# A change to a kernel

A Trainium2 kernel in raw Bass. Each change is traced through the code before it is run; then its result is given, and at the end why.

## The inputs

From the reference program:

~~~python
kernel_name = 'mk_prb_d1_jaxref_r8_e9d5bd'
_drawn_inputs = setup_inputs
def setup_inputs(seed: int=0):
    np.random.seed(seed)
    _w = jnp.asarray
    def _L0_attn_setup():
        import jax, jax.numpy as jnp
        import numpy as np
        EMB, KDIM, B, S = (128, 64, 8, 256)
        key = jax.random.key(seed)
        kx, kq, kk, kv1, kv2 = jax.random.split(key, 5)
        def xavier(k, shape):
            fan_in, fan_out = shape
            lim = (6.0 / (fan_in + fan_out)) ** 0.5
            return jax.random.uniform(k, shape, jnp.float32, -lim, lim)
        return {'x': jax.random.normal(kx, (B, S, EMB), jnp.float32), 'w_q': xavier(kq, (EMB, KDIM)), 'w_k': xavier(kk, (EMB, KDIM)), 'w_v1': xavier(kv1, (EMB, KDIM)), 'w_v2': xavier(kv2, (KDIM, EMB))}
    _L0_attn_in = _L0_attn_setup()
    def _L0_ffn_setup():
        import jax, jax.numpy as jnp
        import numpy as np
        E = 16
        H = 128
        F = 256
        TOP_K = 1
        B, S = (2, 128)
        key = jax.random.key(seed)
        ks = jax.random.split(key, 7)
        s = 0.02
        return {'hidden_states': jax.random.normal(ks[0], (B, S, H), jnp.float32), 'w_router': jax.random.normal(ks[1], (E, H), jnp.float32) * s, 'gate_up_proj': jax.random.normal(ks[2], (E, H, 2 * F), jnp.float32) * s, 'down_proj': jax.random.normal(ks[3], (E, F, H), jnp.float32) * s, 'w_gate': jax.random.normal(ks[4], (F, H), jnp.float32) * s, 'w_up': jax.random.normal(ks[5], (F, H), jnp.float32) * s, 'w_down': jax.random.normal(ks[6], (H, F), jnp.float32) * s}
    _L0_ffn_in = _L0_ffn_setup()
    _d = {'L0_attn_x': _L0_attn_in['x'], 'L0_attn_w_q': _L0_attn_in['w_q'], 'L0_attn_w_k': _L0_attn_in['w_k'], 'L0_attn_w_v1': _L0_attn_in['w_v1'], 'L0_attn_w_v2': _L0_attn_in['w_v2'], 'L0_ffn_w_router': _L0_ffn_in['w_router'], 'L0_ffn_gate_up_proj': _L0_ffn_in['gate_up_proj'], 'L0_ffn_down_proj': _L0_ffn_in['down_proj'], 'L0_ffn_w_gate': _L0_ffn_in['w_gate'], 'L0_ffn_w_up': _L0_ffn_in['w_up'], 'L0_ffn_w_down': _L0_ffn_in['w_down']}
    _x0 = _d['L0_attn_x']
    _d['L0_attn_x'] = jax.random.normal(jax.random.fold_in(jax.random.key(seed), 1), (4, 1024, 128), dtype=_x0.dtype)
    del _x0
    return _d
def setup_inputs(seed=0):
    import zlib
    import numpy as np
    out = dict(_drawn_inputs(seed))
    spreads = {}
    factors = {'L0_ffn_w_router': 8.0,
     'L0_ffn_gate_up_proj': 8.0,
     'L0_ffn_down_proj': 8.0,
     'L0_ffn_w_gate': 6.961,
     'L0_ffn_w_up': 6.905,
     'L0_ffn_w_down': 6.879}
    for name, (base, spread) in spreads.items():
        noise = np.random.default_rng([zlib.crc32(name.encode()), seed]).standard_normal(out[name].shape)
        drawn = base * np.exp(spread * noise) if base else spread * noise
        out[name] = jnp.asarray(drawn.astype(out[name].dtype))
    for name, factor in factors.items():
        out[name] = (out[name] * factor).astype(out[name].dtype)
    return out
~~~

## The kernel

This version passes the check below. Parts that the changes do not touch are left out, as marked.

~~~python
from contextlib import ExitStack
import numpy as np
import concourse.bass as bass
import concourse.mybir as mybir
from concourse.alu_op_type import AluOpType as ALU
ACT = mybir.ActivationFunctionType
AX = mybir.AxisListType
F32 = mybir.dt.float32
F32R = mybir.dt.float32r
BF16 = mybir.dt.bfloat16
I32 = mybir.dt.int32
U32 = mybir.dt.uint32
U16 = mybir.dt.uint16
P = 128
GT = 4
GC = GT * P
# ... lines 17 to 19 left out
def build(nc, x, w_small, w_gate_up, w_down, scratch, out):
    B, S, EMB = x.shape
    NT = B * S // P
    NG = NT // GT
    BT = S // P
    BG = BT // GT
    NE, FE = w_down.shape[1], w_down.shape[2]
    KD = 64
    FC = FE // P
    NS = scratch.shape[0] // P
    NP = NS // 2
    ROW = P + 1
    VR = P + NE
    EB = NE // B
    assert NP % 6 == 0 and NE == 1 << CODE and EMB == P and BG == 2 and FC == 2 and w_gate_up.shape[2] == GC
# ... lines 35 to 42 left out
    with ExitStack() as ctx:
# ... lines 44 to 49 left out
        def sb(name, shape, dt=F32):
            t = nc.alloc_sbuf_tensor_at(name, shape, dt, offset=top[0])
            top[0] += size(shape, dt)
            return t
        def overlay(start, parts):
            got = []
            for name, shape, dt in parts:
                got.append(nc.alloc_sbuf_tensor_at(name, shape, dt, offset=start))
                start += size(shape, dt)
            return got, start
        res = sb("res", [P, NT, P])
        rows = sb("rows", [P, NT, ROW])
        qk_all = sb("qk_all", [P, NT * P])
        vr_all = sb("vr_all", [P, NT, VR])
        weh = sb("weh", [P, NE, 2 * FE], F32R)
        we_raw = nc.alloc_sbuf_tensor_at("we_raw", [P, NE, 2 * FE], F32, offset=top[0])
        wel = sb("wel", [P, NE, 2 * FE], F32R)
        wed = sb("wed", [P, NE, FE])
        identf = sb("identf", [P, P])
        identb = sb("identb", [P, P], BF16)
        causal = sb("causal", [P, P], BF16)
# ... lines 71 to 85 stand in the diff
        blank = sb("blank", [P, ROW])
        xe = [sb(f"xe{q}", [P, 2, ROW]) for q in range(2)]
        q_raw = sb("q_raw", [P, S])
        q_hl = sb("q_hl", [P, S], F32R)
        k_raw = sb("k_raw", [P, S])
        k_hi, k_lo = sb("k_hi", [P, S], F32R), sb("k_lo", [P, S], F32R)
        negmax, den, rden = sb("negmax", [P, BT]), sb("den", [P, BT]), sb("rden", [P, BT])
        att_start = top[0]
        ws_raw = sb("ws_raw", [P, WS])
        wsh = sb("wsh", [P, DOWN0 - QK0], F32R)
        wsl = sb("wsl", [P, DOWN0 - QK0], F32R)
        a, a_end = overlay(top[0], [(f"xn{u}", [P, GT, P], F32) for u in range(2)]
                           + [(f"xth{u}", [P, GC], F32R) for u in range(2)]
                           + [(f"xtl{u}", [P, GC], F32R) for u in range(2)]
                           + [(f"sg{c}", [P, GC], F32) for c in range(FC)]
                           + [(f"h{c}", [P, GC], F32) for c in range(FC)]
                           + [("hot_eq", [P, BT, NE], F32), ("hot_sel", [P, BT, NE], F32),
                              ("hot_first", [P, BT], F32), ("xt", [P, GC], F32)])
        (xn, xth, xtl, sg, h), (hot_eq, hot_sel, hot_first, xt) = [a[2 * n:2 * n + 2] for n in range(5)], a[10:]
# ... lines 105 to 114 stand in the diff
                           + [(f"eh{q}", [P, 2, FE], F32) for q in range(2)]
                           + [(f"eht{q}", [P, 2, FC, P], F32) for q in range(2)]
                           + [(f"y{q}", [P, 2, P], F32) for q in range(2)])
        xeh, xel, esg, eh, eht, y = [d[2 * n:2 * n + 2] for n in range(6)]
        assert max(a_end, b_end, d_end) <= nc.sbuf_usable_end, (a_end, b_end, d_end, nc.sbuf_usable_end)
        def psum(name, cols):
            return ctx.enter_context(nc.psum_tensor(name, [P, cols], F32))
        big = [psum(f"big{n}", 2 * GC) for n in range(2)]
        mid = [psum(f"mid{n}", GC) for n in range(2)]
        acc = [psum(f"acc{n}", GC) for n in range(2)]
        def sem(name, n=None):
            if n is None:
                return ctx.enter_context(nc.semaphore(name))
            return [ctx.enter_context(nc.semaphore(f"{name}{i}")) for i in range(n)]
        x_group_loaded = sem("x_group_loaded", 2)
        x_loaded, we_loaded, wed_loaded = sem("x_loaded", B), sem("we_loaded", B), sem("wed_loaded")
        ws_loaded = sem("ws_loaded")
        blanked, scratch_blank = sem("blanked"), sem("scratch_blank")
        const_made, const_step = sem("const_made"), sem("const_step")
        ws_split, ws_hi = sem("ws_split"), sem("ws_hi")
        v12_done, v12_kept = sem("v12_done"), sem("v12_kept")
        ln_step, var_ready, rstd_ready = sem("ln_step"), sem("var_ready"), sem("rstd_ready")
        xn_ready, rows_kept, xt_done = sem("xn_ready", 2), sem("rows_kept", 2), sem("xt_done", 2)
        xt_kept = sem("xt_kept", 2)
        xth_ready, xtl_ready = sem("xth_ready", 2), sem("xtl_ready", 2)
        vr_done, vr_kept = sem("vr_done", 2), sem("vr_kept", 2)
        qk_done, qk_kept = sem("qk_done", 2), sem("qk_kept", 2)
        gu_done, sg_ready, h_ready = sem("gu_done", 2), sem("sg_ready", 2), sem("h_ready", 2)
        ffn_done, shared_added = sem("ffn_done"), sem("shared_added", 2)
# ... lines 144 to 150 stand in the diff
        k_hi_ready, k_lo_ready = sem("k_hi_ready"), sem("k_lo_ready")
        s_done, max_ready, exp_done = sem("s_done"), sem("max_ready"), sem("exp_done")
        pt_done, pt_ready, pv_done = sem("pt_done"), sem("pt_ready"), sem("pv_done")
        rden_ready, att_added, out_written = sem("rden_ready"), sem("att_added", 2), sem("out_written")
        xe_loaded, ids_kept = sem("xe_loaded", 2), sem("ids_kept")
        xet_done, xeh_ready, xel_ready = sem("xet_done"), sem("xeh_ready"), sem("xel_ready")
        egu_done, esg_ready, eh_ready = sem("egu_done"), sem("esg_ready"), sem("eh_ready")
        eht_done, eht_ready = sem("eht_done"), sem("eht_ready")
        ey_done, y_ready, y_added = sem("ey_done"), sem("y_ready"), sem("y_added", 2)
        primed = [ffn_done, *xt_done, *rows_kept, *h_ready, *shared_added, *vr_kept, *qk_kept, s_done, k_lo_ready,
                  pv_done, pt_done, rden_ready, exp_done, pt_ready, *att_added]
# ... lines 162 to 165 left out
        def flat(ap):
            return ap.rearrange("p a b -> p (a b)")
        def spread(ap, n):
            return ap[:, :, None].to_broadcast([ap.shape[0], ap.shape[1], n])
        def repeat(ap, n):
            return ap[:, None, :].to_broadcast([ap.shape[0], n, ap.shape[1]])
        def phase_a(eng, step):
            step(0, True)
            with eng.Fori(1, B - 1) as b:
                step(b, True)
            step(B - 1, False)
        def phase_c(eng, first_half, second_half, routing=None):
# ... lines 178 to 180 left out
            with eng.Fori(1, B) as b:
                second_half(b - 1, b)
                first_half(b, False)
            second_half(B - 1, None)
        def phase_d(eng, step):
            for p in range(4):
                step(p, p % 2)
            with eng.Fori(0, (NP - 6) // 6) as i:
                for k in range(6):
                    step(6 * i + 4 + k, k % 2, True)
            for p in range(NP - 2, NP + 2):
                step(p, p % 2)
        def live(p, loop):
            return loop or 0 <= p < NP
        def used(p):
            return 1 if isinstance(p, int) and p == NP - 1 else 2
        @block.sync
        def _(sp):
# ... lines 199 to 208 left out
            for b in range(B):
                if b >= 2:
                    load_x(b)
                e = slice(b * EB, (b + 1) * EB)
                sp.dma_start(we_raw[:, e, :], w_gate_up[:, e, :]).then_inc(we_loaded[b], 16)
            sp.wait_ge(blanked, 2)
            sp.dma_start(scratch.rearrange("(t p) r -> p t r", p=P),
                         blank[:, None, :].to_broadcast([P, NS, ROW])).then_inc(scratch_blank, 16)
# ... lines 217 to 225 left out
            for u in range(2):
                sp.wait_ge(qk_kept[u], FIRST + 1)
            load_raw(0)
            for u in range(2):
                sp.wait_ge(qk_kept[u], FIRST + B)
# ... lines 231 to 233 left out
            with sp.Fori(1, B - 1) as b:
# ... lines 235 to 242 left out
            for g in range(BG):
                sp.wait_ge(att_added[g], FIRST + B - 1)
                store((B - 2) * BT + g * GT)
            for u in range(2):
                sp.wait_ge(row_sent[u], 16 * NT // 2)
# ... lines 248 to 251 left out
            def store_last(g):
                sp.wait_ge(att_added[g], FIRST + B)
                store((B - 1) * BT + g * GT)
# ... lines 255 to 262 left out
            with sp.Fori(2, NP // 2) as i:
# ... lines 264 to 269 left out
            sp.wait_ge(out_written, 16 * B * BG)
            sp.wait_ge(scratch_blank, 16)
            for q in range(2):
                sp.wait_ge(y_added[q], 16 * (NP - q))
        @block.gpsimd
        def _(pool):
            for s in primed:
                pool.sem_inc(s, FIRST)
            pool.memset(identf[:, :], 0.0).then_inc(const_step, 1)
            pool.memset(minus_half[:, :], -0.5).then_inc(const_made, 1)
            pool.wait_ge(const_step, 1)
            pool.affine_select(out=identf[:, :], in_=identf[:, :], compare_op=ALU.not_equal, fill=1.0, base=0,
                               pattern=[[-1, P]], channel_multiplier=1).then_inc(const_made, 1)
            def rsqrt(b, u):
                first_batch = isinstance(b, int) and b == 0
                t = slice(u * GT, (u + 1) * GT)
                if first_batch or u == 0:
                    pool.wait_ge(var_ready, u + 1 if first_batch else b + 2)
                pool.tensor_tensor(rstd[:, t], var[:, t], minus_half[:, :], ALU.pow).then_inc(rstd_ready, 1)
            pool.wait_ge(const_made, 2)
            rsqrt(0, 0)
            pool.memset(blank[:, 0:P], 0.0).then_inc(blanked, 1)
            pool.memset(pair_code[:, :], 0.0).then_inc(const_made, 1)
            pool.memset(blank[:, P:ROW].bitcast(I32), NO_TOKEN).then_inc(blanked, 1)
# ... lines 294 to 314 stand in the diff
            def scaled_rows(b, u):
                t = bass.ds((2 * b + u) * GT, GT)
                pool.wait_ge(score_ready, 2 * b + u + 1)
                pool.tensor_tensor(rows[:, t, 0:P], xn[u][:, :, :], spread(score[:, t], P), ALU.mult
                                   ).then_inc(rows_kept[u], 1)
            def weights_lo(b, k):
                e = EB * b + k
                pool.wait_ge(weh_ready, e + 1)
                pool.tensor_tensor(flat(wel[:, bass.ds(e, 1), :]), flat(we_raw[:, bass.ds(e, 1), :]),
                                   flat(weh[:, bass.ds(e, 1), :]).bitcast(F32), ALU.subtract
                                   ).then_inc(wel_ready, 1)
            def step(b, more):
                scaled_rows(b, 0)
                if more:
                    for u in range(2):
# ... lines 330 to 387 stand in the diff
                pool.wait_ge(rows_kept[u], FIRST + B)
            for t in range(NT):
                if t >= 2:
# ... lines 391 to 396 stand in the diff
                    pool.wait_ge(xe_loaded[load % 2], 16 * (load // 2 + 1))
                    pool.tensor_copy(ids[:, 2 * load:2 * load + 2], xe[load % 2][:, :, P].bitcast(U32)
                                     ).then_inc(ids_kept, 1)
                if p == 0:
                    pool.wait_ge(out_written, 16 * B * BG)
                if p >= 0:
                    pool.wait_ge(ids_kept, p + 1)
                    pool.wait_ge(y_ready, p + 1)
                    for t in range(2 * p, 2 * p + used(p)):
                        pool.indirect_dma_start(out_rows, bass.IndirectOffsetOnAxis(ap=ids[:, t:t + 1], axis=0),
                                                y[p % 2][:, t % 2, :], None, bounds_check=NT * P - 1,
                                                oob_is_err=False, compute_op=ALU.add
                                                ).then_inc(y_added[p % 2], 16)
        @block.vector
        def _(dve):
# ... lines 412 to 416 left out
            def statistics(b, tiles):
                if not (isinstance(b, int) and b == 0):
                    dve.wait_ge(rstd_ready, 2 * b)
                for t in tiles:
                    dve.bn_stats(stats[:, t, :], flat(res[:, bass.ds(b * BT + t, 1), :])
                                 ).then_inc(ln_step, 1)
            def statistics_2(b, u=None):
                t, n0 = ln_tiles(b, u)
                dve.wait_ge(ln_step, n0 + (BT if u is None else GT))
                dve.tensor_tensor(total[:, t], mean_e[:, t], mean_o[:, t], ALU.add).then_inc(ln_step, 1)
                dve.tensor_tensor(diff[:, t], mean_e[:, t], mean_o[:, t], ALU.subtract).then_inc(ln_step, 1)
                dve.tensor_tensor(m2[:, t], m2_e[:, t], m2_o[:, t], ALU.add).then_inc(ln_step, 1)
            def statistics_3(b, u=None):
# ... lines 430 to 433 left out
                dve.tensor_scalar(mean[:, t], total[:, t], 0.5, None, ALU.mult).then_inc(ln_step, 1)
                dve.tensor_tensor(sq[:, t], diff[:, t], diff[:, t], ALU.mult).then_inc(ln_step, 1)
            def statistics_4(b, u=None):
                t, n0 = ln_tiles(b, u)
                dve.wait_ge(ln_step, n0 + (BT if u is None else GT) + 5)
                dve.scalar_tensor_tensor(out=both[:, t], in0=sq[:, t], scalar=P / 4, in1=m2[:, t], op0=ALU.mult,
                                         op1=ALU.add).then_inc(ln_step, 1)
            def statistics_5(b, u=None):
                t, n0 = ln_tiles(b, u)
                dve.wait_ge(ln_step, n0 + (BT if u is None else GT) + 6)
                dve.tensor_scalar(var[:, t], both[:, t], 1.0 / P, EPS, ALU.mult, ALU.add).then_inc(var_ready, 1)
            def normalize(b, u):
# ... lines 446 to 449 left out
                for t in range(GT):
                    dve.tensor_scalar(xn[u][:, t, :], flat(res[:, bass.ds(t0 + t, 1), :]),
                                      mean[:, u * GT + t:u * GT + t + 1], rstd[:, u * GT + t:u * GT + t + 1],
                                      ALU.subtract, ALU.mult).then_inc(xn_ready[u], 1)
            def xt_lo(b, u):
                dve.wait_ge(xth_ready[u], b + 1)
                dve.tensor_tensor(xtl[u][:, :], xt[:, :], xth[u][:, :].bitcast(F32), ALU.subtract
                                  ).then_inc(xtl_ready[u], 1)
            def hidden(b, u, c):
# ... lines 459 to 461 left out
                dve.tensor_tensor(h[c][:, :], sg[c][:, :], big[c][:, GC:2 * GC], ALU.mult).then_inc(h_ready[c], 1)
            def add_shared(b, u):
                g = 2 * b + u
                dve.wait_ge(ffn_done, FIRST + g + 1)
                r = flat(res[:, bass.ds(g * GT, GT), :])
                dve.tensor_tensor(r, acc[u][:, :], r, ALU.add).then_inc(shared_added[u], 1)
            def top_logit(b, u):
                g = 2 * b + u
                dve.wait_ge(vr_kept[u], FIRST + 2 * b + 2)
                dve.tensor_reduce(highest[:, bass.ds(g * GT, GT)], vr_all[:, bass.ds(g * GT, GT), P:VR], AX.X,
                                  ALU.max).then_inc(top_ready, 1)
            def to_score(b, u):
                s = score[:, bass.ds((2 * b + u) * GT, GT)]
                dve.wait_ge(tanh_ready, 2 * b + u + 1)
                dve.tensor_scalar(s, s, 0.5, 0.5, ALU.mult, ALU.add).then_inc(score_ready, 1)
            def choose(b, part):
                t = bass.ds(b * BT, BT)
                eq, sel, first = hot_eq[:, :, :], hot_sel[:, :, :], hot_first[:, :]
                if part == 0:
                    dve.wait_ge(top_ready, 2 * b + 2)
                    dve.tensor_tensor(eq, vr_all[:, t, P:VR], spread(highest[:, t], NE), ALU.is_equal
                                      ).then_inc(hot_step, 1)
                if part == 1:
                    dve.wait_ge(hot_step, 3 * b + 1)
                    dve.tensor_tensor(sel, eq, repeat(lastf[:, :], BT), ALU.mult).then_inc(hot_step, 1)
                if part == 2:
                    dve.wait_ge(hot_step, 3 * b + 2)
# ... lines 489 to 496 stand in the diff
                for part in (statistics_2, statistics_3, statistics_4, statistics_5):
                    part(0, u)
            for u in range(2):
                group_statistics(u)
            normalize(0, 0)
            dve.wait_ge(ws_hi, 1)
            dve.tensor_tensor(wsl[:, :], ws_raw[:, QK0:DOWN0], wsh[:, :].bitcast(F32), ALU.subtract
                              ).then_inc(ws_split, 1)
            xt_lo(0, 0)
            dve.wait_ge(x_loaded[1], 16)
            dve.wait_ge(const_made, CONSTS)
            def step(b, more):
# ... lines 509 to 513 left out
                if more:
                    statistics(b + 1, range(BT // 2))
                hidden(b, 0, 0)
                if more:
# ... lines 518 to 521 left out
                if more:
                    statistics(b + 1, range(BT - 2, BT))
                    for part in (statistics_2, statistics_3, statistics_4, statistics_5):
                        part(b + 1)
                top_logit(b, 1)
                if not more:
# ... lines 528 to 531 left out
                if more:
# ... lines 533 to 536 left out
                if more:
                    xt_lo(b + 1, 0)
                choose(b, 2)
                if more:
# ... lines 541 to 545 left out
                if more:
                    normalize(b + 1, 1)
                if isinstance(b, int) and b == 0:
                    for n in range(2, B):
                        dve.wait_ge(x_loaded[n], 16)
            def split_q_lo(b, half):
                cols = slice(half * S // 2, (half + 1) * S // 2)
                dve.wait_ge(q_hi_ready, 2 * b + half + 1)
                dve.scalar_tensor_tensor(out=q_hl[KD:P, cols], in0=q_raw[KD:P, cols], scalar=float(KD) ** -0.5,
                                         in1=q_hl[KD:P, cols].bitcast(F32), op0=ALU.mult, op1=ALU.subtract
                                         ).then_inc(q_lo_ready, 1)
            def split_k(b, half):
                cols = slice(half * S // 2, (half + 1) * S // 2)
                dve.wait_ge(raw_ready, 64 * b + 64)
                dve.wait_ge(s_done, FIRST + b * BT)
                dve.tensor_copy(k_hi[:, cols], k_raw[:, cols]).then_inc(k_hi_ready, 1)
                dve.wait_ge(k_hi_ready, 2 * b + half + 1)
# ... lines 563 to 568 stand in the diff
                                  negate=True).then_inc(max_ready, 1)
            def sums(b):
                dve.wait_ge(exp_done, FIRST + b * BT + BT)
                for g in range(BG):
                    dve.wait_ge(att_added[g], FIRST + b)
                dve.reciprocal(rden[:, :], den[:, :]).then_inc(rden_ready, 1)
            def add_attention(b, g):
                dve.wait_ge(rden_ready, FIRST + b + 1)
                dve.wait_ge(pv_done, FIRST + b * STEPS + (STEPS if g else GT))
                for t in range(GT):
                    r = flat(res[:, bass.ds(b * BT + g * GT + t, 1), :])
                    last = dve.scalar_tensor_tensor(
                        out=r, in0=acc[g][:, t * P:(t + 1) * P], scalar=rden[:, g * GT + t:g * GT + t + 1],
                        in1=r, op0=ALU.mult, op1=ALU.add)
# ... lines 583 to 594 stand in the diff
                    add_attention(b - 1, 1)
            def second_half(b, following):
                sums(b)
                if following is None:
                    add_attention(b, 0)
                    return
                split_k(following, 0)
                split_q_lo(following, 0)
                add_attention(b, 0)
                row_max(following, 0)
                split_q_lo(following, 1)
                row_max(following, 1)
# ... lines 607 to 610 left out
            def step(p, q, loop=False):
                if live(p - 1, loop):
# ... lines 613 to 615 left out
                    dve.tensor_copy(eht[1 - q][:, 0:n, :, :].rearrange("p v c t -> p (v c t)"),
                                    mid[1][:, 0:n * FC * P]).then_inc(eht_ready, 1)
                if live(p, loop):
                    dve.wait_ge(esg_ready, p + 1)
                    n = used(p)
                    dve.tensor_tensor(eh[q][:, 0:n, :], esg[q][:, 0:n, :],
                                      big[q][:, :].rearrange("p (v f) -> p v f", v=2)[:, 0:n, FE:2 * FE],
                                      ALU.mult).then_inc(eh_ready, 1)
                if live(p + 2, loop):
                    rows_lo(p + 2, q)
            def rows_lo(p, q):
                dve.wait_ge(xeh_ready, p + 1)
                n = used(p)
                dve.tensor_tensor(flat(xel[q][:, 0:n, :]), mid[0][:, 0:n * P],
                                  flat(xeh[q][:, 0:n, :]).bitcast(F32), ALU.subtract).then_inc(xel_ready, 1)
            rows_lo(0, 0)
            add_attention(B - 1, 1)
# ... lines 633 to 635 left out
        def _(act):
            def keep_xt(b, u):
# ... lines 638 to 641 left out
                act.copy(xt[:, :], acc[u][:, :]).then_inc(xt_kept[u], 1)
                act.wait_ge(xt_kept[u], b + 1)
                act.wait_ge(gu_done[1], 2 * b + u - 1) if not (isinstance(b, int) and b == 0) else None
                act.copy(xth[u][:, :], xt[:, :]).then_inc(xth_ready[u], 1)
            def keep(b, u):
                g = 2 * b + u
                act.wait_ge(vr_done[u], b + 1)
                act.copy(vr_all[:, bass.ds(g * GT, GT - 1), :],
                         mid[0][:, 0:(GT - 1) * VR].rearrange("p (t n) -> p t n", n=VR)).then_inc(vr_kept[u], 1)
                act.copy(flat(vr_all[:, bass.ds(g * GT + GT - 1, 1), :]), acc[u][:, 0:VR]).then_inc(vr_kept[u], 1)
                act.wait_ge(qk_done[u], b + 1)
                act.copy(qk_all[:, bass.ds(g * GC, GC)], mid[1][:, :]).then_inc(qk_kept[u], 1)
# ... lines 654 to 662 left out
            def weights_hi(b, k):
                e = EB * b + k
                act.copy(flat(weh[:, bass.ds(e, 1), :]), flat(we_raw[:, bass.ds(e, 1), :])).then_inc(weh_ready, 1)
            def step(b, more):
# ... lines 667 to 671 left out
                if not more:
# ... lines 673 to 680 left out
                if more:
# ... lines 682 to 684 left out
                if more:
                    weights_hi(b, 3)
                if isinstance(b, int) and b == 0:
                    for n in range(1, B - 1):
                        act.wait_ge(we_loaded[n], 16)
            def split_q_hi(b, half):
# ... lines 691 to 693 left out
                act.mul(q_hl[:, cols], q_raw[:, cols], float(KD) ** -0.5).then_inc(q_hi_ready, 1)
            def load_table(function):
                act.activation(table_use[:, :], minus_half[:, 0:1], function)
            act.wait_ge(const_made, 1)
            load_table(ACT.Silu)
            act.wait_ge(ws_loaded, 16)
            act.copy(wsh[:, :], ws_raw[:, QK0:DOWN0]).then_inc(ws_hi, 1)
            act.wait_ge(v12_done, 1)
            act.copy(ws_raw[:, V10:V10 + P], mid[1][:, 0:P]).then_inc(v12_kept, 1)
# ... lines 703 to 711 left out
            def keep_pt(b, n):
                _, c0 = block_of(n)
                act.wait_ge(pt_done, FIRST + b * STEPS + n + 1)
                act.wait_ge(pv_done, FIRST + b * STEPS + max(n - 1, 0))
                act.copy(pt[n % 2][:, c0:GC], mid[n % 2][:, c0:GC]).then_inc(pt_ready, 1)
            def first_half(b, first):
                if first:
                    for i in range(2):
                        exp(b, i)
                    split_q_hi(0, 1)
                    exp(b, 2)
# ... lines 723 to 732 stand in the diff
                        exp(b, GT + n - 1)
                        keep_pt(b, n)
                    exp(b, BT - 1)
                    weights_hi(B - 1, EB - 1)
                else:
                    keep_pt(b, 0)
                    exp(b, BT - 2)
                    keep_pt(b, 1)
                    keep_pt(b, 2)
                    exp(b, BT - 1)
                    keep_pt(b, 3)
# ... lines 744 to 756 left out
            def step(p, q, loop=False):
                if live(p - 2, loop):
# ... lines 759 to 761 left out
                    act.copy(flat(y[q][:, 0:n, :]), acc[q][:, 0:n * P]).then_inc(y_ready, 1)
# ... lines 763 to 770 left out
            def rows_hi(p, q):
                act.wait_ge(xet_done, p + 1)
                n = used(p)
                act.copy(flat(xeh[q][:, 0:n, :]), mid[0][:, 0:n * P]).then_inc(xeh_ready, 1)
# ... lines 775 to 778 left out
        def _(pe):
# ... lines 780 to 786 left out
            def warm_up(n):
                for _ in range(n):
                    pe.transpose(mid[0][:, 0:P], identf[:, :], identf[:, :])
# ... lines 790 to 795 left out
            def project_x(b, u):
                pe.wait_ge(xt_kept[u], b + 1)
                pe.wait_ge(vr_kept[1 - u], FIRST + 2 * (b + u))
                for t in range(GT):
                    dst = mid[0][:, t * VR:(t + 1) * VR] if t < GT - 1 else acc[u][:, 0:VR]
# ... lines 801 to 805 left out
                pe.wait_ge(qk_kept[1 - u], FIRST + b + u)
                product(mid[1][:, :], small(QK0, QK0 + P), (xth[u][:, :], xtl[u][:, :])).then_inc(qk_done[u], 1)
# ... lines 808 to 813 left out
            def down(b, u):
                pe.wait_ge(vr_kept[u], FIRST + 2 * b + 2)
# ... lines 816 to 824 left out
            def step(b, more):
# ... lines 826 to 834 left out
                if more:
                    transpose_x(b + 1, 0)
                gate_up(b, 1, 1)
            pe.wait_ge(const_made, 2)
            warm_up(12)
            pe.wait_ge(ws_loaded, 16)
            pe.matmul(mid[1][:, 0:P], ws_raw[0:KD, V10:V10 + P], ws_raw[0:KD, V20:V20 + P], start=True, stop=True
                      ).then_inc(v12_done, 1)
            warm_up(16)
            transpose_x(0, 0)
            pe.wait_ge(v12_kept, 1)
# ... lines 846 to 854 stand in the diff
                pe.wait_ge(xel_ready, p)
                for v in range(used(p)):
                    last = pe.transpose(mid[0][:, v * P:(v + 1) * P], xe[q][:, v, 0:P], identf[:, :])
                last.then_inc(xet_done, 1)
            def scores(b, i):
                if i % GT == 0:
                    pe.wait_ge(q_lo_ready, 2 * b + i // GT + 1)
                    pe.wait_ge(k_lo_ready, FIRST + 2 * b + i // GT + 1)
                if isinstance(b, int) and b == 0 and i < 2:
                    pe.wait_ge(h_ready[i], FIRST + 2 * B)
                pe.wait_ge(exp_done, FIRST + b * BT + max(i - 1, 0))
# ... lines 866 to 874 left out
            def transposes(b, n):
# ... lines 876 to 879 left out
                for r in range(c0 // P, GT):
                    last = pe.transpose(mid[n % 2][:, r * P:(r + 1) * P],
                                        prob[g * GT + r][:, kb * P:(kb + 1) * P], identf[:, :])
                last.then_inc(pt_done, 1)
            def weigh(b, n):
# ... lines 885 to 889 left out
                v = flat(vr_all[:, bass.ds(b * BT + kb, 1), 0:P])
                for r in range(c0 // P, GT):
                    cols = slice(r * P, (r + 1) * P)
                    last = pe.matmul(acc[g][:, cols], pt[n % 2][:, cols], v, start=kb == 0 and r == 0,
                                     stop=True, skip_group_check=True)
                last.then_inc(pv_done, 1)
            def first_half(b, first):
                if first:
                    for i in range(GT):
                        scores(b, i)
                        if i == 0:
                            rank()
# ... lines 902 to 908 stand in the diff
                    scores(b, BT - 1)
                for n in range(GT):
                    if first and n + 1 < GT:
                        scores(b, GT + n + 1)
                    if first and n == GT - 1:
                        weigh(b, n)
                        warm_up(12)
                        transposes(b, n + 1)
                    else:
                        transposes(b, n + 1)
                        weigh(b, n)
# ... lines 920 to 932 left out
            words = step_experts[0:1, :].bitcast(I32)
            word = [None]
            def experts(p, q):
                if q == 0:
                    word[0] = pe.value_load(words[0:1, bass.ds(p // 2, 1)])
                e = [pe.snap((word[0] >> (4 * q + n) * CODE) & (NE - 1)) for n in range(4)]
                return e[:2], e[2:]
            def gate_up(p, q, v, e, loop):
# ... lines 941 to 943 left out
                w = [flat(m[:, bass.ds(e[v], 1), :]) for m in (weh, wel)]
                product(big[q][:, v * GC:(v + 1) * GC], (xeh[q][:, v, :], xel[q][:, v, :]), w
                        ).then_inc(egu_done, 1)
            def transpose_hidden(p, q):
                pe.wait_ge(eh_ready, p + 1)
                pe.wait_ge(eht_ready, p)
                for v in range(used(p)):
                    for c in range(FC):
                        n = v * FC + c
                        last = pe.transpose(mid[1][:, n * P:(n + 1) * P], eh[q][:, v, c * P:(c + 1) * P],
                                            identf[:, :])
                last.then_inc(eht_done, 1)
            def down(p, q, e):
                pe.wait_ge(eht_ready, p + 1)
                pe.wait_ge(y_ready, p)
                if isinstance(p, int) and p < 2:
                    pe.wait_ge(att_added[q], FIRST + B)
                for v in range(used(p)):
                    for c in range(FC):
                        last = pe.matmul(acc[q][:, v * P:(v + 1) * P], eht[q][:, v, c, :],
                                         flat(wed[:, bass.ds(e[v], 1), c * P:(c + 1) * P]), start=c == 0,
# ... lines 965 to 968 left out
                if live(p, loop):
                    for v in range(used(p)):
                        gate_up(p, q, v, e, loop)
                if live(p - 2, loop):
                    down(p - 2, q, e_before)
                if live(p - 1, loop):
                    transpose_hidden(p - 1, 1 - q)
                if live(p + 2, loop):
                    transpose_rows(p + 2, q)
            pe.wait_ge(wel_ready, NE)
            pe.wait_ge(wed_loaded, 16)
# ... lines 980 to 987 stand in the diff
def block_of(n):
    kb = n if n < GT else n - GT
    return kb, (kb if n < GT else max(kb - GT, 0)) * P
def kernel(L0_attn_x, L0_attn_w_q, L0_attn_w_k, L0_attn_w_v1, L0_attn_w_v2, L0_ffn_w_router,
           L0_ffn_gate_up_proj, L0_ffn_down_proj, L0_ffn_w_gate, L0_ffn_w_up, L0_ffn_w_down):
    import concourse.bacc as bacc
    from concourse.bass_utils import run_bass_kernel_spmd
    x = np.ascontiguousarray(L0_attn_x)
    F = L0_ffn_w_down.shape[1]
    E = L0_ffn_down_proj.shape[0]
    w_down = np.transpose(L0_ffn_w_down).reshape(F // P, P, P).transpose(1, 0, 2).reshape(P, F)
# ... lines 999 to 1010 left out
    scratch = nc.dram_tensor("scratch", (slot_tiles * P, P + 1), F32, kind="Internal").ap()
# ... lines 1012 to 1014 left out
~~~

## The check

Each version is built for the chip and then run in the instruction-level simulator with its race detector on. The run must end, and the outputs must be finite and agree with the reference within bounds. A version can fail by a data race, a semaphore race, a deadlock, NaN or inf, wrong values, a read of memory that it has not written, or a refusal by the build. The simulator fills memory that was never written with NaN and refuses most reads of bytes that still belong to an earlier tile.

## Change 1, to the kernel above

~~~diff
--- before.py
+++ after.py
@@ -71,15 +71,18 @@
         before = sb("before", [P, P], BF16)
         onesb = sb("onesb", [P, P], BF16)
         lastf = sb("lastf", [P, NE])
-        upto = sb("upto", [P, NE, NE])
-        slotno = sb("slotno", [P, NS])
+        same_expert = sb("same_expert", [P, NE, NT], BF16)
+        ones_e = sb("ones_e", [P, NE])
+        slot_first = sb("slot_first", [1, NS])
         stats = sb("stats", [P, BT, 6])
         total, mean, diff, sq, m2, both, var, rstd = [sb(f"ln{i}", [P, BT]) for i in range(8)]
         minus_half = sb("minus_half", [P, GT])
         table_use = sb("table_use", [P, 1])
         highest, score = sb("highest", [P, NT]), sb("score", [P, NT])
-        onehot = sb("onehot", [P, NT, NE], BF16)
+        onehot = sb("onehot", [P, NE, NT], BF16)
+        upto_tile = sb("upto_tile", [P, NE, NT], BF16)
         slot = sb("slot", [P, NT], U32)
+        tile_expert = sb("tile_expert", [1, NS])
         pair_code = sb("pair_code", [1, 2 + NP + 2])
         step_experts = sb("step_experts", [1, NP + 2], U16)
         ids = sb("ids", [P, NS], U32)
@@ -105,10 +108,8 @@
         c, c_end = overlay(att_start, [(f"prob{i}", [P, (i + 1) * P], F32) for i in range(BT)]
                            + [(f"pt{n}", [P, GC], F32) for n in range(2)])
         prob, pt = c[:BT], c[BT:]
-        (rt_eq, rt_sel, rt_ranks, rt_small), b_end = overlay(c_end, [
-            ("rt_eq", [P, NS, NE], F32), ("rt_sel", [P, NE, NE], F32), ("rt_ranks", [P, NT, NE], F32),
-            ("rt_small", [P, 2, NE], F32)])
-        rt_counts = rt_eq[:, 0:NT, :]
+        (rt_slots, rt_over, rt_small), b_end = overlay(c_end, [
+            ("rt_slots", [P, NE, NT], F32), ("rt_over", [1, NS, NE], F32), ("rt_small", [P, 4, NE], F32)])
         d, d_end = overlay(att_start, [(f"xeh{q}", [P, 2, P], F32R) for q in range(2)]
                            + [(f"xel{q}", [P, 2, P], F32R) for q in range(2)]
                            + [(f"esg{q}", [P, 2, FE], F32) for q in range(2)]
@@ -144,7 +145,8 @@
         top_ready, tanh_ready, score_ready = sem("top_ready"), sem("tanh_ready"), sem("score_ready")
         hot_step, onehot_ready = sem("hot_step"), sem("onehot_ready")
         weh_ready, wel_ready = sem("weh_ready"), sem("wel_ready")
-        rt_step, ranked, ranks_kept = sem("rt_step"), sem("ranked"), sem("ranks_kept")
+        tiles_summed, ranked, ranks_used = sem("tiles_summed"), sem("ranked"), sem("ranks_used")
+        starts_step, slots_step, table_step = sem("starts_step"), sem("slots_step"), sem("table_step")
         slots_ready, experts_ready = sem("slots_ready"), sem("experts_ready")
         row_sent = sem("row_sent", 2)
         raw_ready, q_hi_ready, q_lo_ready = sem("raw_ready"), sem("q_hi_ready"), sem("q_lo_ready")
@@ -294,21 +296,21 @@
             rsqrt(0, 1)
             pool.memset(identb[:, :], 0.0).then_inc(const_step, 1)
             pool.memset(causal[:, :], 0.0).then_inc(const_step, 1)
-            pool.memset(before[:, :], 1.0).then_inc(const_step, 1)
-            pool.memset(upto[:, :, :], 1.0).then_inc(const_step, 1)
+            pool.memset(before[:, :], -1.0).then_inc(const_step, 1)
+            pool.memset(same_expert[:, :, :], 1.0).then_inc(const_step, 1)
             pool.memset(onesb[:, :], 1.0).then_inc(const_made, 1)
+            pool.memset(ones_e[:, :], 1.0).then_inc(const_made, 1)
             pool.wait_ge(const_step, 5)
+            pool.memset(same_expert[:, :, 0:1], 0.0).then_inc(const_made, 1)
             pool.affine_select(out=identb[:, :], in_=identb[:, :], compare_op=ALU.not_equal, fill=1.0, base=0,
                                pattern=[[-1, P]], channel_multiplier=1).then_inc(const_made, 1)
             pool.affine_select(out=causal[:, :], in_=causal[:, :], compare_op=ALU.is_ge, fill=MASKED, base=0,
                                pattern=[[-1, P]], channel_multiplier=1).then_inc(const_made, 1)
-            pool.affine_select(out=before[:, :], in_=before[:, :], compare_op=ALU.is_gt, fill=0.0, base=0,
-                               pattern=[[1, P]], channel_multiplier=-1).then_inc(const_made, 1)
-            pool.affine_select(out=upto[:, :, :], in_=upto[:, :, :], compare_op=ALU.is_ge, fill=0.0, base=0,
-                               pattern=[[1, NE], [-1, NE]], channel_multiplier=0).then_inc(const_made, 1)
+            pool.affine_select(out=before[:, :], in_=before[:, :], compare_op=ALU.is_ge, fill=0.0, base=0,
+                               pattern=[[-1, P]], channel_multiplier=1).then_inc(const_made, 1)
             pool.iota(lastf[:, :], pattern=[[-1, NE]], base=NE, channel_multiplier=0,
                       allow_small_or_imprecise_dtypes=True).then_inc(const_made, 1)
-            pool.iota(slotno[:, :], pattern=[[1, NS]], base=0, channel_multiplier=0,
+            pool.iota(slot_first[:, :], pattern=[[P, NS]], base=0, channel_multiplier=0,
                       allow_small_or_imprecise_dtypes=True).then_inc(const_made, 1)
             pool.iota(rows[:, :, P].bitcast(I32), pattern=[[P, NT]], base=0, channel_multiplier=1
                       ).then_inc(const_made, 1)
@@ -330,58 +332,9 @@
                         rsqrt(b + 1, u)
                 weights_lo(b, 0)
                 scaled_rows(b, 1)
-                for k in range(1, EB):
+                for k in range(1, EB if more else EB - 1):
                     weights_lo(b, k)
             phase_a(pool, step)
-            step_no = [0]
-            def done(ins):
-                step_no[0] += 1
-                ins.then_inc(rt_step, 1)
-                pool.wait_ge(rt_step, step_no[0])
-            def sum_to_first(part, n):
-                while n > 1:
-                    n //= 2
-                    done(pool.tensor_tensor(part(0, n), part(0, n), part(n, 2 * n), ALU.add))
-            def sums_up_to(tiles_counts):
-                s = 1
-                while s < NT:
-                    v = tiles_counts.rearrange("p (k s) e -> p k s e", s=2 * s)
-                    done(pool.tensor_tensor(v[:, :, 2 * s - 1, :], v[:, :, 2 * s - 1, :], v[:, :, s - 1, :], ALU.add))
-                    s *= 2
-                s //= 4
-                while s:
-                    v = tiles_counts.rearrange("p (k s) e -> p k s e", s=2 * s)
-                    done(pool.tensor_tensor(v[:, 1:, s - 1, :], v[:, 1:, s - 1, :], v[:, :-1, 2 * s - 1, :], ALU.add))
-                    s //= 2
-            counts, upto_tiles, over = rt_counts[:, NT - 1, :], rt_sel[:, :, 0], rt_eq[0:1, :, 0]
-            tiles, start = (rt_small[:, i, :] for i in range(2))
-            pool.wait_ge(ranks_kept, 2)
-            sums_up_to(rt_counts)
-            done(pool.tensor_scalar(tiles, counts, 1.0 / P, 0.5 - 0.5 / P, ALU.mult, ALU.add))
-            done(pool.tensor_scalar(tiles, tiles, ROUND, None, ALU.add))
-            done(pool.tensor_scalar(tiles, tiles, -ROUND, None, ALU.add))
-            done(pool.tensor_tensor(rt_sel[:, :, :], upto[:, :, :], repeat(tiles, NE), ALU.mult))
-            sum_to_first(lambda a, b: rt_sel[:, :, a:b], NE)
-            done(pool.tensor_tensor(start, upto_tiles, tiles, ALU.subtract))
-            done(pool.tensor_scalar(start, start, float(P), None, ALU.mult))
-            done(pool.tensor_tensor(rt_ranks[:, 1:, :], rt_ranks[:, 1:, :], rt_counts[:, :-1, :], ALU.add))
-            done(pool.tensor_tensor(rt_ranks[:, :, :], rt_ranks[:, :, :], repeat(start, NT), ALU.add))
-            done(pool.tensor_tensor(rt_ranks[:, :, :], rt_ranks[:, :, :], onehot[:, :, :], ALU.mult))
-            sum_to_first(lambda a, b: rt_ranks[:, :, a:b], NE)
-            pool.tensor_copy(slot[:, :], rt_ranks[:, :, 0]).then_inc(slots_ready, 1)
-            done(pool.tensor_tensor(rt_eq[0:1, :, :], spread(slotno[0:1, :], NE), repeat(upto_tiles[0:1, :], NS),
-                                    ALU.subtract))
-            done(pool.tensor_scalar(rt_eq[0:1, :, :], rt_eq[0:1, :, :], 0.0, None, ALU.is_ge))
-            sum_to_first(lambda a, b: rt_eq[0:1, :, a:b], NE)
-            done(pool.tensor_scalar(over, over, float(NE - 1), None, ALU.min))
-            pairs = over.rearrange("p (n v) -> p n v", v=2)
-            code = pair_code[:, 2:2 + NP]
-            done(pool.tensor_scalar(code, pairs[:, :, 1], float(1 << CODE), None, ALU.mult))
-            done(pool.tensor_tensor(code, code, pairs[:, :, 0], ALU.add))
-            both = rt_eq[0:1, 0:NP + 2, 1]
-            done(pool.tensor_scalar(both, pair_code[:, 0:NP + 2], float(1 << 2 * CODE), None, ALU.mult))
-            done(pool.tensor_tensor(both, both, pair_code[:, 2:NP + 4], ALU.add))
-            pool.tensor_copy(step_experts[:, :], both).then_inc(experts_ready, 1)
             pool.wait_ge(slots_ready, 1)
             pool.wait_ge(scratch_blank, 16)
             for u in range(2):
@@ -391,6 +344,7 @@
                     pool.wait_ge(row_sent[t % 2], 16 * (t // 2))
                 pool.indirect_dma_start(scratch, bass.IndirectOffsetOnAxis(ap=slot[:, t:t + 1], axis=0),
                                         rows[:, t, :], None).then_inc(row_sent[t % 2], 16)
+            weights_lo(B - 1, EB - 1)
             for p in range(-AHEAD, NP):
                 if p + AHEAD < NP:
                     load = p + AHEAD
@@ -489,8 +443,8 @@
                     dve.tensor_reduce(first, sel, AX.X, ALU.max).then_inc(hot_step, 1)
                 if part == 3:
                     dve.wait_ge(hot_step, 3 * b + 3)
-                    dve.tensor_tensor(onehot[:, t, :], sel, spread(first, NE), ALU.is_equal
-                                      ).then_inc(onehot_ready, 1)
+                    dve.tensor_tensor(onehot[:, :, t].rearrange("p e t -> p t e"), sel, spread(first, NE),
+                                      ALU.is_equal).then_inc(onehot_ready, 1)
             def group_statistics(u):
                 dve.wait_ge(x_group_loaded[u], 16)
                 statistics(0, range(u * GT, (u + 1) * GT))
@@ -563,6 +517,47 @@
                 dve.tensor_tensor(k_lo[:, cols], k_raw[:, cols], k_hi[:, cols].bitcast(F32), ALU.subtract
                                   ).then_inc(k_lo_ready, 1)
             phase_a(dve, step)
+            def sum_tiles():
+                dve.wait_ge(onehot_ready, B)
+                dve.tensor_tensor_scan(flat(upto_tile[:, :, :]), flat(same_expert[:, :, :]), flat(onehot[:, :, :]),
+                                       0.0, ALU.mult, ALU.add).then_inc(tiles_summed, 1)
+            padded, ends, starts, rounded = (rt_small[:, n, :] for n in range(4))
+            def place_experts():
+                dve.wait_ge(ranked, 1)
+                dve.tensor_scalar(rounded, mid[1][:, 0:NE], (P - 1) / 2, ROUND, ALU.add, ALU.add
+                                  ).then_inc(starts_step, 1)
+                dve.wait_ge(starts_step, 1)
+                dve.tensor_scalar(padded, rounded, -ROUND, None, ALU.add).then_inc(starts_step, 1)
+                dve.wait_ge(starts_step, 2)
+                dve.tensor_tensor_scan(ends, ones_e[:, :], padded, 0.0, ALU.mult, ALU.add).then_inc(starts_step, 1)
+                dve.wait_ge(starts_step, 3)
+                dve.tensor_tensor(starts, ends, padded, ALU.subtract).then_inc(starts_step, 1)
+            def place_tokens():
+                dve.wait_ge(starts_step, 4)
+                dve.tensor_tensor(rt_slots[:, :, :], mid[0][:, :].rearrange("p (e t) -> p e t", t=NT),
+                                  spread(starts, NT), ALU.add).then_inc(ranks_used, 1)
+                dve.wait_ge(ranks_used, 1)
+                dve.tensor_tensor(rt_slots[:, :, :], rt_slots[:, :, :], onehot[:, :, :], ALU.mult
+                                  ).then_inc(slots_step, 1)
+                dve.wait_ge(slots_step, 1)
+                dve.tensor_reduce(slot[:, :], rt_slots[:, :, :].rearrange("p e t -> p t e"), AX.X, ALU.max
+                                  ).then_inc(slots_ready, 1)
+            def name_experts():
+                dve.tensor_tensor(rt_over[:, :, :], spread(slot_first[:, :], NE), repeat(ends[0:1, :], NS), ALU.is_ge
+                                  ).then_inc(table_step, 1)
+                dve.wait_ge(table_step, 1)
+                dve.tensor_reduce(tile_expert[:, :], rt_over[:, :, :], AX.X, ALU.add).then_inc(table_step, 1)
+                dve.wait_ge(table_step, 2)
+                dve.tensor_scalar(tile_expert[:, :], tile_expert[:, :], float(NE - 1), None, ALU.min
+                                  ).then_inc(table_step, 1)
+                dve.wait_ge(table_step, 3)
+                pairs = tile_expert[:, :].rearrange("p (n v) -> p n v", v=2)
+                dve.scalar_tensor_tensor(out=pair_code[:, 2:2 + NP], in0=pairs[:, :, 1], scalar=float(1 << CODE),
+                                         in1=pairs[:, :, 0], op0=ALU.mult, op1=ALU.add).then_inc(table_step, 1)
+                dve.wait_ge(table_step, 4)
+                dve.scalar_tensor_tensor(out=step_experts[:, :], in0=pair_code[:, 0:NP + 2],
+                                         scalar=float(1 << 2 * CODE), in1=pair_code[:, 2:NP + 4], op0=ALU.mult,
+                                         op1=ALU.add).then_inc(experts_ready, 1)
             def row_max(b, i):
                 dve.wait_ge(s_done, FIRST + b * BT + i + 1)
                 dve.tensor_reduce(negmax[:, i:i + 1], big[i % 2][:, 0:(i + 1) * P], AX.X, ALU.max,
@@ -583,12 +578,17 @@
                 last.then_inc(att_added[g], 1)
             def first_half(b, first):
                 if first:
+                    sum_tiles()
                     for i in range(BT - 2):
                         row_max(b, i)
                         if i == 1:
                             split_k(0, 1)
                             split_q_lo(0, 1)
                             add_shared(B - 1, 1)
+                            place_experts()
+                            place_tokens()
+                        if i == 3:
+                            name_experts()
                 row_max(b, BT - 2)
                 row_max(b, BT - 1)
                 if not first:
@@ -723,10 +723,6 @@
                     for u in range(2):
                         act.wait_ge(shared_added[u], FIRST + B)
                         act.wait_ge(rows_kept[u], FIRST + B)
-                    for n in range(2):
-                        act.wait_ge(ranked, 1)
-                        act.copy(flat((rt_ranks, rt_counts)[n][:, :, :]), mid[n][:, 0:NT * NE]
-                                 ).then_inc(ranks_kept, 1)
                     exp(b, 3)
                     keep_pt(b, 0)
                     for n in range(1, GT):
@@ -846,9 +842,12 @@
             phase_a(pe, step)
             def rank():
                 pe.wait_ge(const_made, CONSTS)
-                pe.wait_ge(onehot_ready, B)
-                pe.matmul(mid[0][:, 0:NT * NE], before[:, :], flat(onehot[:, :, :]), start=True, stop=True)
-                pe.matmul(mid[1][:, 0:NT * NE], onesb[:, :], flat(onehot[:, :, :]), start=True, stop=True
+                pe.wait_ge(vr_kept[1], FIRST + 2 * B)
+                pe.wait_ge(qk_kept[1], FIRST + B)
+                pe.wait_ge(tiles_summed, 1)
+                pe.matmul(mid[1][:, 0:NE], onesb[:, :], upto_tile[:, :, NT - 1], start=True, stop=True)
+                pe.matmul(mid[0][:, :], before[:, :], flat(onehot[:, :, :]), start=True, stop=False)
+                pe.matmul(mid[0][:, :], onesb[:, :], flat(upto_tile[:, :, :]), start=False, stop=True
                           ).then_inc(ranked, 1)
             def transpose_rows(p, q):
                 pe.wait_ge(xe_loaded[q], 8 * (p - q) + 16)
@@ -902,7 +901,7 @@
                         if i == 1:
                             down(B - 1, 1)
                     scores(b, GT)
-                    pe.wait_ge(ranks_kept, 2)
+                    pe.wait_ge(ranks_used, 1)
                     transposes(b, 0)
                 else:
                     transposes(b, 0)
@@ -980,8 +979,8 @@
             pe.wait_ge(experts_ready, 1)
             transpose_rows(1, 1)
             phase_d(pe, step)
-CONSTS = 11
-ROUND = float(1 << 23)
+CONSTS = 12
+ROUND = float(1 << 30)
 CODE = 4
 AHEAD = 4
 FIRST = 1
~~~

### Trace

1. The diff, hunk by hunk.
 - Buffers: `upto` and `slotno` go; `same_expert`, `ones_e`, `slot_first`, `upto_tile`, `tile_expert` come; `onehot` becomes `[P, NE, NT]`.
 - Overlay: `rt_slots`, `rt_over`, `rt_small` replace the four `rt_*` names after `c_end`.
 - Semaphores: `rt_step` and `ranks_kept` go; `tiles_summed`, `ranks_used`, `starts_step`, `slots_step`, `table_step` come.
 - Pool constants: `before` is -1 on one triangle; `same_expert` has column 0 cleared; one iota changes.
 - Pool tail: the routing block is removed; one `weights_lo` moves after the row scatters.
 - Vector: `choose` part 3 writes a permuted `onehot`; four routing functions are added and called in `first_half`.
 - Scalar: two PSUM copies go.
 - Tensor: `rank` uses three matmuls, with new waits; the first transpose waits `ranks_used`.
 - Constants: `CONSTS = 12`, `ROUND = 2^30`.

2. Constant counts. `const_step` collects `identf`, `identb`, `causal`, `before`, `same_expert`: 5, matching `wait_ge(const_step, 5)`. The clear of `same_expert[:, :, 0:1]` follows that wait, so the two overlapping memsets are ordered. `const_made` collects `minus_half`, `identf`, `pair_code`, `onesb`, `ones_e`, the clear, `identb`, `causal`, `before`, `lastf`, `slot_first`, `rows`: 12. Vector executes `dve.wait_ge(const_made, CONSTS)` before its loop, so `same_expert`, `ones_e`, `slot_first` and `pair_code` are written before it reads them. Tensor repeats the wait in `rank`.

3. Space. x is (4, 1024, 128), so NT = 32 and NE = 16. NS is set in left-out lines; 48 is the natural size (at most 47 tiles, NP = 24). Against the old layout, `same_expert` is 16*32*2 = 1024 bytes, as `upto` was; `ones_e` adds 64, `upto_tile` 1024, `tile_expert` 192: +1280.
 Up to `wed`: 16384+16512+16384+18432+32768+32768+16384 = 149632. Constants and small buffers up to `ids`, padded to 32, bring 156032; `blank` and `xe` 158688; the five q/k buffers and three statistics 179264. The overlay holds 4*WS, twice the split width, 20480 and 3104. With WS near 1168 and a split of 640 the end is near 212640, against about 208 KiB. WS, the initial `top[0]` and `nc.sbuf_usable_end` are in left-out lines or the builder, so a total cannot be fixed; the estimate fits narrowly. The routing overlay itself ends near `att_start + 22528 + 2048 + 3072 + 256`, below `a_end`. This remains a build risk.

4. Does the scan give running tile counts? `onehot[:, :, t].rearrange("p e t -> p t e")` puts `BT` tiles in columns of each expert row. The flat scan does state = `same_expert`*state + `onehot`; the zero at t = 0 restarts each of the 16 rows. At t = 31 the value is at most 32, exact in bf16. All four choices are complete through `dve.wait_ge(onehot_ready, B)`. All inputs start at partition 0, so the Trainium skill's quadrant hazard for two SBUF inputs does not apply. No narrow PSUM write is made, since `upto_tile` is SBUF.

5. Are the ranks right? The select value is p - f, so `before[k, m]` stays -1 where k >= m. The first `mid[0]` matmul gives minus the tokens at or after m in the tile; the second adds all tokens through that tile. Token 0 of tile 0 gets -count + count = 0; token 127 gets the count of the first 127; tile 31 adds 31 full tiles. This is the number of earlier tokens of that expert. `start=True, stop=False` then `start=False, stop=True` covers 512 fp32 columns, exactly one bank. The separate `mid[1]` result, 16 columns from the stride-32 view `upto_tile[:, :, NT - 1]`, is the total count.

6. Does `ROUND = 2^30` spoil the values? Spacing there is 128. Count 0 gives 63.5, rounded to 0; 1 gives 64.5, rounded to 128; 128 gives 191.5, rounded to 128; 129 gives 192.5, rounded to 256. No tie occurs, since every sum ends in .5. `padded` is thus already in rows. `ends` is its running sum and `starts` is `ends - padded`. The old `*P` is rightly absent.

7. Slots and table. `rt_slots * onehot` keeps one nonnegative value per token and the max selects it, exact when converted to U32. `slot_first` is 0, 128, ..., and counting `slot_first >= ends[e]` names the expert, capped at 15. `pair_code` becomes 16*odd + even, and `step_experts` is `pair_code[i]*256 + pair_code[i+2]`, at most 65535 in U16. Columns 0, 1 and the last two keep the zeros of the memset. Values agree with the removed block.

8. Same-engine dependencies. The Trainium skill says consecutive VectorE instructions without a semaphore can read stale data. `starts_step` goes 1, 2, 3, 4 with a wait on each; `ranks_used`, then `slots_step`, guard `rt_slots`; `table_step` 1..4 guards `rt_over`, `tile_expert`, `pair_code`. `name_experts` reads `ends`, covered by the waits on 3 and 4. No link is missing.

9. PSUM banks. Could `rank` overwrite data the scalar engine still copies? `vr_kept[1]` gains 2 per batch and reaches FIRST+2B after both copies; `qk_kept[1]` reaches FIRST+B after the `mid[1]` copy. `rank` waits for both. `ranked` sits on the last of three matmuls, which complete in order, so it also covers `mid[1]`. The next `mid` writer, `transposes(b, 0)`, waits `ranks_used`, raised by the reader of `mid[0]`, which itself waits `starts_step` 4, after the `mid[1]` read. No bank conflict.

10. Overlay reuse. `rt_*` can lie on `sg` or `h`. `place_experts` comes after `add_shared(B - 1, 1)`, which waits `ffn_done` FIRST+2B: the last down matmul is complete, so its `h` inputs and their `sg` reads are finished. `prob` and `pt` end at `c_end`, so they miss `rt_*`. Removing the scalar wait on `ranked` leaves `shared_added` and `rows_kept` FIRST+B before `exp(b, 3)`, which cover the FFN and `xn` reads. This closes.

11. Cycles. Tensor: scores 0, rank, scores 1, down, scores 2, 3, 4, `ranks_used`. Vector: scan, maxima 0 and 1, split half 1, `add_shared`, experts, tokens, maxima 2, 3, table. Rank needs only the scan, which precedes every maximum. Scores 4 needs half-1 splits and earlier exps; none needs a transpose. No cycle.

12. Moved weight. Pool's final step runs k = 0..2, and k = 3 waits `weh_ready` 16, raised by `weights_hi(B - 1, EB - 1)` in the scalar's `first_half`. Tensor waits `wel_ready` NE before expert use. The scatters wait `slots_ready`, and `rows` through `rows_kept`. Nothing printed before phase D waits for this weight.

13. Operand legality. The only PSUM operands of new vector work are single inputs. The U32 reduce is a max; the add reduce is fp32. The bf16 scan output is exact in value; whether the builder objects to it is not shown, and the Trainium skill does not say.

14. Forecast: no race, cycle or wrong value follows from the printed lines. The riskiest access is the vector read of `mid[0]` and `mid[1]`, closed by `ranked` before it and `pe.wait_ge(ranks_used, 1)` after it. What remains is a build refusal over space or the bf16 scan; a pass is more likely.

Verdict before the run: it passes the check (chance of passing: 80 in 100).

### Result

The version passed the check. It also gave the right result on a Trainium2 chip.

## Why change 1 passed

A near version was refused by the build:

~~~text
AssertionError: affine_select: compare_op=is_le must be one of is_gt, is_ge, is_equal, not_equal, the comparisons TENSOR_SCALAR_AFFINE_SELECT encodes (neuron-cc: NCC_IXCG808 "Unimplemented ALU opcode"); for < / <= negate base, channel_multiplier and the pattern steps and use is_gt / is_ge
  line 1012, in kernel: build(nc, *args, scratch, out)
  line 276, in build: @block.gpsimd
  line 309, in _: pool.affine_select(out=before[:, :], in_=before[:, :], compare_op=ALU.is_le, fill=0.0, base=0,
~~~

From that version to this one:

~~~diff
--- before.py
+++ after.py
@@ -307,6 +307,6 @@
             pool.affine_select(out=causal[:, :], in_=causal[:, :], compare_op=ALU.is_ge, fill=MASKED, base=0,
                                pattern=[[-1, P]], channel_multiplier=1).then_inc(const_made, 1)
-            pool.affine_select(out=before[:, :], in_=before[:, :], compare_op=ALU.is_le, fill=0.0, base=0,
-                               pattern=[[1, P]], channel_multiplier=-1).then_inc(const_made, 1)
+            pool.affine_select(out=before[:, :], in_=before[:, :], compare_op=ALU.is_ge, fill=0.0, base=0,
+                               pattern=[[-1, P]], channel_multiplier=1).then_inc(const_made, 1)
             pool.iota(lastf[:, :], pattern=[[-1, NE]], base=NE, channel_multiplier=0,
                       allow_small_or_imprecise_dtypes=True).then_inc(const_made, 1)
@@ -541,5 +541,5 @@
                                   ).then_inc(slots_step, 1)
                 dve.wait_ge(slots_step, 1)
-                dve.tensor_reduce(slot[:, :], rt_slots[:, :, :].rearrange("p e t -> p t e"), AX.X, ALU.add
+                dve.tensor_reduce(slot[:, :], rt_slots[:, :, :].rearrange("p e t -> p t e"), AX.X, ALU.max
                                   ).then_inc(slots_ready, 1)
             def name_experts():
~~~

The change turns `before` into an inclusive triangle of -1. In `rank()`, minus the tokens at or after this one, plus `onesb` times `upto_tile`, must leave the count of earlier tokens of that expert. The mask therefore has to keep -1 exactly where the partition is at or after the column. This version writes `compare_op=ALU.is_ge`, `pattern=[[-1, P]], channel_multiplier=1`: it keeps the -1 of `in_` where p - f >= 0 and writes the fill 0.0 elsewhere.

The near version wrote the same triangle as f - p <= 0, with `compare_op=ALU.is_le`, `pattern=[[1, P]], channel_multiplier=-1`. The build refused it: the message names `is_le` on `out=before[:, :]`. The deciding rule comes from the message: the instruction encodes only is_gt, is_ge, is_equal and not_equal, and for `<=` the base, multiplier and steps are to be negated. With base 0, that negation gives the passing lines exactly.

The other differing line, `ALU.add` against `ALU.max` into the U32 `slot`, was not reached by that build; its fate is not run. With one nonzero expert per token the two give the same number.

In PSUM, `ranked` orders the vector reads after the matmuls, and `pe.wait_ge(ranks_used, 1)` holds back the next `mid` writes.

The trace in hindsight. Step 5 decided it: it derives the inclusive triangle from p - f and the earlier-token count from the two matmuls; steps 8 to 11 close ordering.

Step 11 is false in "Rank needs only the scan": `rank` also waits `const_made` CONSTS, `vr_kept[1]` FIRST + 2 * B and `qk_kept[1]` FIRST + B, as steps 2 and 9 say. Those come from the constants and the scalar engine's phase A copies, so no cycle follows.

Step 3 rested on a guessed WS and split width, and step 13 left open the bf16 scan. The result settles both: the kernel fits and the scan is accepted. Step 13 took the U32 reduce as a max without testing whether the new `affine_select` operands are encodable, the point where the near version failed.

To carry over. When a change flips a mask built with `affine_select`, check both that the comparison is one the instruction encodes and that the negated pattern and multiplier keep the intended triangle, diagonal included.
